# A change to a kernel

A Trainium2 kernel in raw Bass. Each change is traced through the code before it is run; then its result is given, and at the end why.

## The inputs

From the reference program:

~~~python
kernel_name = 'mk_seq_preln_d1_jaxref_r8_549cf1'
_drawn_inputs = setup_inputs
def setup_inputs(seed: int=0):
    np.random.seed(seed)
    _w = jnp.asarray
    def _L0_attn_setup():
        import jax, jax.numpy as jnp
        import numpy as np
        EPS = 1e-05
        HEADS = 16
        DIM_HEAD = 64
        SCALE = DIM_HEAD ** (-0.5)
        def _layernorm(x, g, b):
            mu = jnp.mean(x, axis=-1, keepdims=True)
            var = jnp.var(x, axis=-1, keepdims=True)
            return (x - mu) * jax.lax.rsqrt(var + EPS) * g + b
        key = jax.random.key(seed)
        ks = jax.random.split(key, 4)
        b, n, dim = (2, 256, 128)
        inner = HEADS * DIM_HEAD
        x = jax.random.normal(ks[0], (b, n, dim), dtype=jnp.float32)
        Wq = jax.random.normal(ks[1], (dim, inner), dtype=jnp.float32) * dim ** (-0.5)
        Wkv = jax.random.normal(ks[2], (dim, 2 * DIM_HEAD), dtype=jnp.float32) * dim ** (-0.5)
        Wo = jax.random.normal(ks[3], (inner, dim), dtype=jnp.float32) * inner ** (-0.5)
        return {'x': x, 'ln1_g': jnp.ones((dim,), jnp.float32), 'ln1_b': jnp.zeros((dim,), jnp.float32), 'Wq': Wq, 'Wkv': Wkv, 'Wo': Wo, 'ln2_g': jnp.ones((dim,), jnp.float32), 'ln2_b': jnp.zeros((dim,), jnp.float32)}
    _L0_attn_in = _L0_attn_setup()
    def _L0_ffn_setup():
        import jax, jax.numpy as jnp
        import numpy as np
        H = 128
        F = 512
        E = 8
        TOP_K = 2
        B, S = (1, 256)
        key = jax.random.key(seed)
        k0, k1, k2, k3 = jax.random.split(key, 4)
        hidden_states = jax.random.normal(k0, (B, S, H), dtype=jnp.float32)
        gate_w = jax.random.normal(k1, (E, H), dtype=jnp.float32) * 0.02
        gate_up_w = jax.random.normal(k2, (E, 2 * F, H), dtype=jnp.float32) * 0.02
        down_w = jax.random.normal(k3, (E, H, F), dtype=jnp.float32) * 0.02
        return {'hidden_states': hidden_states, 'gate_w': gate_w, 'gate_up_w': gate_up_w, 'down_w': down_w}
    _L0_ffn_in = _L0_ffn_setup()
    _d = {'L0_attn_x': _L0_attn_in['x'], 'L0_attn_ln1_g': _L0_attn_in['ln1_g'], 'L0_attn_ln1_b': _L0_attn_in['ln1_b'], 'L0_attn_Wq': _L0_attn_in['Wq'], 'L0_attn_Wkv': _L0_attn_in['Wkv'], 'L0_attn_Wo': _L0_attn_in['Wo'], 'L0_attn_ln2_g': _L0_attn_in['ln2_g'], 'L0_attn_ln2_b': _L0_attn_in['ln2_b'], 'L0_ffn_gate_w': _L0_ffn_in['gate_w'], 'L0_ffn_gate_up_w': _L0_ffn_in['gate_up_w'], 'L0_ffn_down_w': _L0_ffn_in['down_w']}
    _x0 = _d['L0_attn_x']
    _d['L0_attn_x'] = jax.random.normal(jax.random.fold_in(jax.random.key(seed), 1), (4, 512, 128), dtype=_x0.dtype)
    del _x0
    return _d
def setup_inputs(seed=0):
    import zlib
    import numpy as np
    out = dict(_drawn_inputs(seed))
    spreads = {'L0_attn_ln1_g': (1.0, 0.2),
     'L0_attn_ln1_b': (0.0, 0.1),
     'L0_attn_ln2_g': (1.0, 0.2),
     'L0_attn_ln2_b': (0.0, 0.1)}
    factors = {'L0_ffn_gate_w': 8.0, 'L0_ffn_gate_up_w': 8.0, 'L0_ffn_down_w': 8.0}
    for name, (base, spread) in spreads.items():
        noise = np.random.default_rng([zlib.crc32(name.encode()), seed]).standard_normal(out[name].shape)
        drawn = base * np.exp(spread * noise) if base else spread * noise
        out[name] = jnp.asarray(drawn.astype(out[name].dtype))
    for name, factor in factors.items():
        out[name] = (out[name] * factor).astype(out[name].dtype)
    return out
~~~

## The kernel

This version passes the check below. Parts that the changes do not touch are left out, as marked.

~~~python
from contextlib import ExitStack
import concourse.bass as bass
from concourse import mybir
F32 = mybir.dt.float32
F32R = mybir.dt.float32r
U32 = mybir.dt.uint32
ALU = mybir.AluOpType
ACT = mybir.ActivationFunctionType
AX_X = mybir.AxisListType.X
P = 128
HEADS = 16
DH = 64
EPS = 1e-5
UH = 8
# ... lines 15 to 21 stand in the diff
    slots, lead = UH * JT, MAX_LEAD
    placed = []
    def place(slot, order, kind, u, a):
        placed.append((slot, order, (kind, u, a)))
    for n, kind in enumerate(IN_STEPS):
        place(FIRST_V_AT if kind in ("V", "VC") else -1000 + n, 4, kind, 0, 0)
        for b in range(1, units // 2):
            place(2 * slots * (b - 1) + IN_AT[n] + (LATER if b == 1 else 0), 4, kind, b, 0)
    for b in range(units // 2 - 1):
        at, lag = (AFTER_AT, 2) if b < units // 2 - 2 else (LATE_AFTER_AT, 0.25)
        for n, kind in enumerate(AFTER_STEPS):
# ... lines 33 to 35 left out
    for pair in range(units * UP):
        u, p = divmod(pair, UP)
        at = (-30, -13, *FIRST_Q_AT)[pair] if pair < 4 else 8 * pair - 19 - lead
# ... lines 39 to 48 left out
    for n, (head, _) in enumerate(shifts(units)):
        place(FIRST_SHIFT_AT[n] if n < 2 else JT * head - lead + 1, 3, "SHIFT", n, 0)
    for u in range(units):
        after = slots * (u + 1)
# ... lines 53 to 69 left out
AFTER_AT = (29, 30, 33, 43, 51, 52, 54, 54, 55, 57, 58, 60, 63, 67, 69, 71, 72, 73)
LATE_AFTER_AT = (29, 30, 33, 41, 45, 47, 48, 48, 49, 50, 52, 53, 54, 55, 56, 58, 59, 60)
# ... lines 72 to 79 left out
FIRST_Q_AT = (-3, 3)
# ... lines 81 to 84 left out
def shifts(units):
    return [(0, 2), (2, 2)] + [(head, 4) for head in range(4, units * UH, 4)]
EXPERTS = 8
# ... lines 88 to 95 stand in the diff
def kernel_body(nc, x, ln1_g, ln1_b, wq, wkv, wo, ln2_g, ln2_b, gate_wT, gate_upT, downT,
                              eye, head_rows, sum_rows, low_parts, lower, out):
    NB, S, D = x.shape
    T = NB * S
    TPB = S // P
    E = gate_wT.shape[1]
    F = gate_upT.shape[2] // 2
    FC = F // P
    UNITS = NB * HEADS // UH
# ... lines 105 to 108 left out
    out_t = out.rearrange("b (p t) d -> b p t d", t=TPB)
    sorted_rows = nc.dram_tensor("sorted_rows", [(E + 1) * T, ROW], F32).ap()
    parts = nc.dram_tensor("parts", [TOP_K * T, P], F32).ap()
# ... lines 112 to 118 stand in the diff
    shift_heads = shifts(UNITS)
    first_heads = [head for head, _ in shift_heads]
    last_unit = UNITS - 1
    with ExitStack() as whole:
        def sb(stack, name, shape, dt=F32):
            return stack.enter_context(nc.sbuf_tensor(name, shape, dt))
        def ps(stack, name, shape):
            return stack.enter_context(nc.psum_tensor(name, shape, F32))
        def sem(name):
            return whole.enter_context(nc.semaphore(name))
# ... lines 129 to 143 left out
        before = sb(whole, "before", [P, P])
        ones = sb(whole, "ones", [P, P])
# ... lines 146 to 164 left out
        place_f = sb(whole, "place_f", [P, TOP_K, TPB])
        place_i = sb(whole, "place_i", [P, TOP_K, TPB], U32)
        more = sb(whole, "more", [P, E])
# ... lines 168 to 180 stand in the diff
        rih = sb(whole, "rih", [P, S], F32R)
        rhl = sb(whole, "rhl", [P, S], F32R)
        low_rows = sb(whole, "low_rows", [P, 1])
# ... lines 184 to 188 left out
        pv_ps = ps(whole, "pv_ps", [P, S])
        sum_ps = ps(whole, "sum_ps", [P, S])
# ... lines 191 to 215 left out
        rows_filled = sem("rows_filled")
        picked_ready = sem("picked_ready")
        rank_mm = sem("rank_mm")
        rank_read = sem("rank_read")
        place_ready = sem("place_ready")
        rows_sent = sem("rows_sent")
# ... lines 222 to 227 stand in the diff
            count["dve"] += 1
            dve.wait_ge(dve_own, count["dve"])
        def link_pool(pool, ins):
            ins.then_inc(pool_own, 1)
            count["pool"] += 1
            pool.wait_ge(pool_own, count["pool"])
# ... lines 234 to 246 left out
        def ln_rsqrt(pool, twice=False):
            scale, add = (1.0 + EPS, EPS * EPS) if twice else (1.0, EPS)
# ... lines 249 to 266 left out
        def after_tensor(pe, kind, b, bank):
# ... lines 268 to 285 left out
            if kind == "RANK":
                pe.wait_ge(picked_ready, b + 1)
                if b == 0:
                    pe.wait_ge(consts_set, 1)
                nc.tensor.matmul(bank[:, 0:TPB * E], before[:, :], picked[:, :, :].rearrange("p t e -> p (t e)"),
# ... lines 291 to 297 stand in the diff
        def after_scalar(act, kind, b, bank):
            if b == LB and kind in ("YT", "YADD", "XNORM"):
                return
            if kind == "YT":
                act.wait_ge(y_turned, b + 1)
                nc.scalar.activation(z[:, :, :], bank[:, :].rearrange("p (t d) -> p t d", d=P),
                                     ACT.Copy).then_inc(z_ready, 1)
            if kind == "YADD":
                ln_apply(act, z, z).then_inc(y_normed, 1)
            if kind == "XNORM":
                if b >= 1:
                    act.wait_ge(x3_turned, b)
                    act.wait_ge(x3_copied, b)
                    act.wait_ge(rows_sent, 16 * TOP_K * TPB * b)
                ln_apply(act, xr[:, 0, :, 0:P], x1[:, b * TPB:(b + 1) * TPB, :]).then_inc(x3_ready, 1)
            if kind == "X3T":
                act.wait_ge(x3_turned, b + 1)
                nc.scalar.activation(x3T[:, :], bank[:, :], ACT.Copy).then_inc(x3T_ready, 1)
                act.wait_ge(x3_ready, b + 1)
                nc.scalar.activation(xr[:, 1, :, 0:P], xr[:, 0, :, 0:P], ACT.Copy).then_inc(x3_copied, 1)
            if kind == "CHOOSE0":
                act.wait_ge(logit_less, b + 1)
                nc.scalar.activation(pr[:, :, :], pr[:, :, :], ACT.Exp).then_inc(prob_exp, 1)
# ... lines 321 to 326 left out
        def after_gpsimd(pool, kind, b):
            if kind in ("YSTAT", "XSTAT"):
                if b == LB:
                    count["ln_pool"] += 1
                    pool.wait_ge(ln_stats, count["ln_pool"])
                    nc.gpsimd.tensor_tensor(rstd[:, :], var_eps[:, :], minus_half[:, :], ALU.pow).then_inc(ln_rstd, 1)
                else:
                    ln_rsqrt(pool)
            if kind == "YADD" and b < LB:
                pool.wait_ge(y_normed, b + 1)
                pool.wait_ge(x1_offset, b + 1)
                tiles = x1[:, b * TPB:(b + 1) * TPB, :]
                link_pool(pool, nc.gpsimd.tensor_tensor(z[:, :, :], z[:, :, :],
                                                        g2[:, :].unsqueeze(1).broadcast_to([P, TPB, P]), ALU.mult))
                nc.gpsimd.tensor_tensor(tiles, tiles, z[:, :, :], ALU.add).then_inc(y_added, 1)
            if kind == "PLACE":
                if b == 0:
                    pool.wait_ge(rows_filled, 16 * FILLS)
                else:
                    pool.wait_ge(rows_sent, 16 * TOP_K * TPB * b)
                link_pool(pool, nc.gpsimd.tensor_copy(xr[:, :, :, P + 1].bitcast(U32), ids[:, b, :, :]))
                pool.wait_ge(place_ready, b + 1)
                pool.wait_ge(x3_copied, b + 1)
        def send_rows(i):
            n, t = divmod(i, TPB)
            nc.gpsimd.indirect_dma_start(
                out=sorted_rows, out_offset=bass.IndirectOffsetOnAxis(ap=place_i[:, n, t:t + 1], axis=0),
                in_=xr[:, n, t, :], in_offset=None, bounds_check=E * T - 1,
                oob_is_err=False).then_inc(rows_sent, 16)
# ... lines 356 to 395 left out
        def after_vector(dve, kind, b, bank):
# ... lines 397 to 451 left out
            if kind == "PLACE":
                dve.wait_ge(rank_mm, b + 1)
                if b == 0:
# ... lines 455 to 461 stand in the diff
                        in1=bank[:, TPB * E:(TPB + 1) * E].unsqueeze(2).broadcast_to([P, E, JS]), op0=ALU.add,
                        op1=ALU.is_lt)
                counted.then_inc(rank_read, 1)
                dve.wait_ge(rank_read, b + 1)
                link(dve, nc.vector.tensor_tensor(of_pick[:, :, :, :], pick[:, :, :, :],
                                                  rank[:, :, :].unsqueeze(1).broadcast_to([P, TOP_K, TPB, E]),
# ... lines 468 to 496 stand in the diff
                link(dve, nc.vector.tensor_tensor(passed[:, 0:count, :], passed[:, 0:count, :],
# ... lines 498 to 516 stand in the diff
            pv_mm raw_ready prob_folded head_sum sum_mm recip_done norm_mm ao_ready
            out_mm""".split()
# ... lines 519 to 532 left out
        def tail_vector(dve, kind, u, a):
# ... lines 534 to 555 left out
        def tail_scalar(act, kind, u, a):
            if kind == "RAW":
                k = u * UP + a
                act.wait_ge(pv_mm, k + 1)
                if k >= RAW_SLOTS:
                    act.wait_ge(ao_ready, k - RAW_SLOTS + 1)
                nc.scalar.activation(raw[:, k % RAW_SLOTS, :], pv_ps[:, :], ACT.Copy).then_inc(raw_ready, 1)
            if kind == "OUT" and (u * UP + a) % PAIRS == PAIRS - 1:
                b = (u * UP + a) // PAIRS
                act.wait_ge(out_mm, PAIRS * (b + 1))
                if b >= 1:
                    act.wait_ge(y_turned, b)
                if b >= 1:
                    act.wait_ge(logit_mm, b)
                nc.scalar.activation(yT[:, :], y_ps[:, :], ACT.Copy).then_inc(y_ready, 1)
# ... lines 571 to 601 left out
        tail_steps = [step for step in steps[last_pv:] if step[0] in ("RAW", "RECIP", "RSPLIT", "NORM", "OUT")]
        assert all(step in tail_steps or step[0] in ("PV", "SUM") for step in steps[last_pv:])
        steps = [step for step in steps if step not in tail_steps]
        with ExitStack() as att:
            q_hl = sb(att, "q_hl", [P, Q_SLOTS, S], F32R)
            q_hm = sb(att, "q_hm", [P, Q_SLOTS, S], F32R)
# ... lines 608 to 620 left out
            wvh = sb(att, "wvh", [P, DH], F32R)
            wvl = sb(att, "wvl", [P, DH], F32R)
            rowmax = sb(att, "rowmax", [P, 2, TPB, 4])
# ... lines 624 to 630 stand in the diff
            hs_raw = prob[:, 1, 1, :].rearrange("p (u n) -> p u n", n=P)
            max_ps = ps(att, "max_ps", [P, 2, S])
# ... lines 633 to 638 stand in the diff
            @block.sync
            def _(sp):
                sp.dma_start(x1[:, 0:TPB, :], x_t[0]).then_inc(x1_in[0], 16)
                for dst, src in ((ident[:, :], eye), (gcol[:, :], ln1_g.rearrange("(p o) -> p o", o=1)),
                                 (bcol[:, :], ln1_b.rearrange("(p o) -> p o", o=1)),
                                 (hs_raw, head_rows), (sumsel[:, :, :], sum_rows), (low_rows[:, :], low_parts)):
                    sp.dma_start(dst, src).then_inc(consts_in, 16)
                sp.dma_start(wk_raw[:, 0:DH], wkv[:, 0:DH]).then_inc(wkv_in, 16)
                sp.dma_start(wk_raw[:, DH:P], wkv[:, 0:DH]).then_inc(wkv_in, 16)
                sp.dma_start(wv_raw, wkv[:, DH:2 * DH]).then_inc(wkv_in, 16)
                sp.dma_start(wq_raw, wq).then_inc(wq_in, 16)
                sp.dma_start(wof[:, :, :], wo.rearrange("(c p) n -> p c n", p=P)).then_inc(wo_in, 16)
                for b in range(1, NB):
                    sp.dma_start(x1[:, b * TPB:(b + 1) * TPB, :], x_t[b]).then_inc(x1_in[b], 16)
                for dst, src in ((g2[:, :], ln2_g.partition_broadcast(P)), (b2[:, :], ln2_b.partition_broadcast(P)),
                                 (gw[:, :], gate_wT), (tri[:, :, :], lower)):
                    sp.dma_start(dst, src).then_inc(consts2_in, 16)
                for kind, u, a in steps:
                    if kind == "SHIFT":
                        head, heads = shift_heads[u]
# ... lines 659 to 675 stand in the diff
                pool.wait_ge(half_set, 1)
                def split(raw_ap, high, low, done):
                    link_pool(pool, nc.gpsimd.tensor_scalar(high, raw_ap, 1.0, 1.0, ALU.mult, ALU.mult))
                    nc.gpsimd.tensor_tensor(low, raw_ap, high.bitcast(F32), ALU.subtract).then_inc(done, 1)
                def set_constants(pool):
                    link_pool(pool, nc.gpsimd.memset(blank[:, :, :], 0.0))
                    nc.gpsimd.memset(blank[:, :, P + 1].bitcast(U32), NOWHERE).then_inc(blank_set, 1)
# ... lines 683 to 741 left out
            def _(dve):
                nc.vector.memset(kly[DH:DH + 1, :, :].bitcast(F32), 1.0).then_inc(ones_set, 1)
                for kind, u, a in steps:
# ... lines 745 to 782 left out
                    if kind == "EXP" and a % JT >= 1 and vector_sums(u * UH + a // JT):
                        head, jt = u * UH + a // JT, a % JT
# ... lines 785 to 798 left out
            def _(act):
                for kind, u, a in steps:
# ... lines 801 to 810 left out
                    if kind == "K":
                        act.wait_ge(k_mm, b + 1)
                        nc.scalar.activation(khh[:, b % 2, :], k_bank(b)[:, :], ACT.Copy).then_inc(kh_ready, 1)
                    if kind == "VC":
                        act.wait_ge(v_mm, b + 1)
                        nc.scalar.activation(v[:, b % 2, :, :], q_ps[:, 0:TPB * DH].rearrange("p (t d) -> p t d", d=DH),
                                             ACT.Copy).then_inc(v_ready, 1)
                    if kind == "SHIFT":
# ... lines 819 to 825 stand in the diff
                        k = u * UP + a
                        act.wait_ge(q_mm, k + 1)
                        if 2 * k >= Q_SLOTS:
                            act.wait_ge(score_mm, (2 * k + 2 - Q_SLOTS) * JT)
                        for hd in range(2):
                            nc.scalar.activation(q_hl[0:DH, (2 * k + hd) % Q_SLOTS, :], q_ps[DH * hd:DH * hd + DH, :],
                                                 ACT.Copy).then_inc(q_hi, 1)
                    if kind == "EXP":
                        k = u * UH * JT + a
                        head, jt = divmod(k, JT)
# ... lines 836 to 852 left out
            def _(pe):
# ... lines 854 to 864 left out
                for kind, u, a in steps:
# ... lines 866 to 904 left out
                    if kind == "SHIFT":
                        head, heads = shift_heads[u]
# ... lines 907 to 913 left out
                    if kind == "EXP":
# ... lines 915 to 917 left out
                            pe.wait_ge(ones_set, 1)
                        if a == 0 and u % 2 == 0:
# ... lines 920 to 926 stand in the diff
                            pe.wait_ge(exp_done, k - 1)
                        keys = slice(jt * P, (jt + 1) * P)
                        slot = k // JT % Q_SLOTS
# ... lines 930 to 934 left out
                    if kind == "PV":
# ... lines 936 to 942 left out
                        for hd in range(2):
                            head = 2 * k + hd
# ... lines 945 to 952 left out
        with ExitStack() as moe:
            GU, DN = 2 * F, FC * P
            wh = sb(moe, "wh", [P, E * GU], F32R)
# ... lines 956 to 994 stand in the diff
                    step = 1
                    if turn in ROW_SENDS:
                        step = 0
                    elif turn >= ROW_SENDS.stop:
# ... lines 999 to 1040 stand in the diff
                    for n in range(TOP_K):
                        sp.dma_start(part_in[:, b, n, :, :], parts[n * T + b * S:n * T + (b + 1) * S, :].rearrange(
                            "(p t) d -> p t d", t=TPB)).then_inc(parts_in[b], 16)
                for b in range(NB):
                    sp.wait_ge(out_ready, b + 1)
                    sp.dma_start(out_t[b], x1[:, b * TPB:(b + 1) * TPB, :]).then_inc(out_sent, 16)
                sp.wait_ge(out_sent, 16 * NB)
            @block2.gpsimd
            def _(pool):
                def send(k):
                    pool.wait_ge(eow_ready, k + 1)
                    nc.gpsimd.indirect_dma_start(
# ... lines 1053 to 1069 stand in the diff
                    for tile in range(results_due(k - 1), results_due(k)):
                        send(tile)
            @block2.vector
            def _(dve):
                def x_low(k):
                    dve.wait_ge(xeh_ready, k + 1)
                    if k >= 2:
                        dve.wait_ge(up_mm, k - 1)
                    nc.vector.tensor_tensor(xel[:, k % 2, :], xt_ps[:, :], xeh[:, k % 2, :].bitcast(F32),
                                            ALU.subtract).then_inc(xel_ready, 1)
                def hidden(k):
                    dve.wait_ge(gelu_done, k + 1)
                    dve.wait_ge(up_mm, k + 1)
                    if k >= 2:
                        dve.wait_ge(ht_mm, k - 1)
                    nc.vector.tensor_tensor(ha[:, k % 2, :], up_ps[:, k % 2, :], gl[:, k % 2, :],
# ... lines 1086 to 1111 stand in the diff
                    tiles = x1[:, b * TPB:(b + 1) * TPB, :]
                    dve.wait_ge(parts_in[b], 32)
                    link(dve, nc.vector.tensor_tensor(tiles, tiles, part_in[:, b, 0, :, :], ALU.add))
                    nc.vector.tensor_tensor(tiles, tiles, part_in[:, b, 1, :, :], ALU.add).then_inc(out_ready, 1)
            @block2.scalar
            def _(act):
# ... lines 1118 to 1129 stand in the diff
                        act.wait_ge(ha_ready, k - 1)
                    nc.scalar.activation(gl[:, k % 2, :], gate_ps[:, k % 2, :], ACT.Gelu).then_inc(gelu_done, 1)
                def take_turned(k):
                    act.wait_ge(ht_mm, k + 1)
# ... lines 1134 to 1151 stand in the diff
                    if k < NT:
# ... lines 1153 to 1171 stand in the diff
                def turn_hidden(k):
                    pe.wait_ge(ha_ready, k + 1)
                    if k >= 1:
                        pe.wait_ge(ht_ready, k)
                    for c in range(FC):
                        part = slice(c * P, (c + 1) * P)
                        last = nc.tensor.transpose(ht_ps[:, part], ha[:, k % 2, part], ident[:, :])
                    last.then_inc(ht_mm, 1)
                def down(k):
                    pe.wait_ge(ht_ready, k + 1)
                    if k >= 1:
                        pe.wait_ge(eow_ready, k)
                    for c in range(FC):
                        last = nc.tensor.matmul(down_ps[:, :], ht[:, k % 2, c * P:(c + 1) * P],
                                                wd[:, weights(k, DN, c * P, P)], start=c == 0, stop=c == FC - 1)
                    last.then_inc(down_mm, 1)
                def between_step(kind):
                    if kind in ("X3T", "LOGIT", "RANK"):
# ... lines 1190 to 1220 stand in the diff
                    if k == 2:
# ... lines 1222 to 1229 stand in the diff
    head_rows = np.zeros((P, UP, P), np.float32)
    for i in range(UH):
        for part in range(2):
# ... lines 1233 to 1237 left out
    for rest in (0, 2):
# ... lines 1239 to 1268 left out
~~~

## The check

Each version is built for the chip and then run in the instruction-level simulator with its race detector on. The run must end, and the outputs must be finite and agree with the reference within bounds. A version can fail by a data race, a semaphore race, a deadlock, NaN or inf, wrong values, a read of memory that it has not written, or a refusal by the build. The simulator fills memory that was never written with NaN and refuses most reads of bytes that still belong to an earlier tile.

## Change 1, to the kernel above

~~~diff
--- before.py
+++ after.py
@@ -15,7 +15,7 @@
 UP = UH // 2
 JT = 4
 TOP_K = 2
-Q_SLOTS = 12
+Q_SLOTS = 10
 SUM_SLOTS = 6
 RAW_SLOTS = 5
 def attention_schedule(units):
@@ -88,8 +88,10 @@
 SLOT = P
 ROW = P + 2
 NOWHERE = 1 << 20
-FIRST_TILES = 17
-EARLY_WEIGHTS = 6
+LIST_TILES = (9, 8)
+FIRST_TILES = sum(LIST_TILES)
+RAW_TILES = LIST_TILES[0]
+EARLY_ROWS = 2
 EARLY_SENDS = 4
 AFTER_STEPS = ("YT", "YSTAT", "YADD", "XSTAT", "XNORM", "X3T", "LOGIT", "CHOOSE0", "CHOOSE1", "CHOOSE2",
                "CHOOSE3", "CHOOSE4", "CHOOSE5", "RANK", "PLACE", "LIST0", "LIST1", "LIST2")
@@ -112,7 +114,8 @@
     NT = (TOP_K * T + E * (SLOT - 1)) // SLOT
     REST = NT - FIRST_TILES
     JS = T // SLOT
-    assert FIRST_TILES * SLOT < TOP_K * (NB - 1) * S - E * (SLOT - 1) + SLOT
+    for count, batches in ((LIST_TILES[0], NB - 2), (FIRST_TILES, NB - 1)):
+        assert count * SLOT < TOP_K * batches * S - E * (SLOT - 1) + SLOT
     LB = NB - 1
     FILLS = (E + 1) * T // S
     steps = attention_schedule(UNITS)
@@ -168,13 +171,14 @@
         more_upto = sb(whole, "more_upto", [P, E])
         begun = sb(whole, "begun", [P, E + 1])
         turned_from = sb(whole, "turned_from", [P, E])
+        taken = sb(whole, "taken", [P, E])
         passed = sb(whole, "passed", [P, REST, E])
         tile_e = sb(whole, "tile_e", [P, REST])
         tile_j = sb(whole, "tile_j", [P, REST])
         tile_at = sb(whole, "tile_at", [P, 2, NT], U32)
         steps_more = sb(whole, "steps_more", [P, E, JS])
-        raw_early = sb(whole, "raw_early", [P, EARLY_WEIGHTS * 2 * F])
-        raw_w = [raw_early[:, n * 2 * F:(n + 1) * 2 * F] for n in range(EARLY_WEIGHTS)]
+        raw_w = sb(whole, "raw_w", [P, E * 2 * F])
+        xs_early = sb(whole, "xs_early", [P, EARLY_ROWS, ROW])
         psums = sb(whole, "psums", [P, SUM_SLOTS, S])
         sumsel = sb(whole, "sumsel", [P, 3, 32])
         headsel = sb(whole, "headsel", [P, UP, P], F32R)
@@ -222,6 +226,7 @@
         tiles_ready = sem("tiles_ready")
         w_in = [sem(f"w_in{e}") for e in range(E)]
         down_mm = sem("down_mm")
+        xs_in = [sem(f"xs_in{k}") for k in range(NT)]
         count = {"dve": 0, "pool": 0, "ln": 0, "ln_pool": 0, "ln_dve": 0}
         def link(dve, ins):
             ins.then_inc(dve_own, 1)
@@ -291,7 +296,7 @@
                                  start=True, stop=False)
                 last = nc.tensor.matmul(bank[:, 0:TPB * E], ones[:, :],
                                         upto[:, 0:TPB, :].rearrange("p t e -> p (t e)"), start=False, stop=True)
-                if b >= LB - 1:
+                if b >= LB - 2:
                     last = nc.tensor.matmul(bank[:, TPB * E:(TPB + 1) * E], ones[:, :], upto[:, TPB, :], start=True,
                                             stop=True)
                 last.then_inc(rank_mm, 1)
@@ -455,7 +460,7 @@
                     dve.wait_ge(consts_set, 1)
                 counted = nc.vector.tensor_tensor(rank[:, :, :], bank[:, 0:TPB * E].rearrange("p (t e) -> p t e", e=E),
                                                   bases[:, :].unsqueeze(1).broadcast_to([P, TPB, E]), ALU.add)
-                if b >= LB - 1:
+                if b >= LB - 2:
                     link(dve, counted)
                     counted = nc.vector.scalar_tensor_tensor(
                         out=steps_more[:, :, :], in0=steps_of[:, :, :], scalar=float(SLOT - 1 if b < LB else 0),
@@ -468,29 +473,30 @@
                                                   ALU.mult))
                 link(dve, nc.vector.tensor_reduce(place_f[:, :, :], of_pick[:, :, :, :], AX_X, ALU.add))
                 nc.vector.tensor_copy(place_i[:, :, :], place_f[:, :, :]).then_inc(place_ready, 1)
-            if kind in ("LIST0", "LIST1", "LIST2") and b >= LB - 1:
-                list_tiles(dve, kind, b == LB)
-        def list_tiles(dve, kind, rest):
-            count = REST if rest else FIRST_TILES
+            if kind in ("LIST0", "LIST1", "LIST2") and b >= LB - 2:
+                list_tiles(dve, kind, b - (LB - 2))
+        def list_tiles(dve, kind, n):
+            first = sum(LIST_TILES[:n])
+            rest = n == len(LIST_TILES)
+            count = REST if rest else LIST_TILES[n]
             links = [P, count, E]
             if kind == "LIST0":
                 link(dve, nc.vector.tensor_reduce(more[:, :], steps_more[:, :, :], AX_X, ALU.add))
-                if rest:
+                if n:
                     link(dve, nc.vector.tensor_tensor(more[:, :], more[:, :], begun[:, 0:E], ALU.subtract))
                 other = more[:, :].unsqueeze(1).broadcast_to([P, E, E])
                 link(dve, nc.vector.tensor_tensor(cmp[:, 0, :, :], other, tri[:, :, :], ALU.mult))
                 link(dve, nc.vector.tensor_reduce(more_upto[:, :], cmp[:, 0, :, :], AX_X, ALU.add))
                 if not rest:
-                    link(dve, nc.vector.tensor_scalar(turned_from[:, :], more_upto[:, :], -1.0, float(FIRST_TILES), ALU.mult,
-                                                      ALU.add))
-                    link(dve, nc.vector.scalar_tensor_tensor(out=begun[:, 0:E], in0=turned_from[:, :], scalar=0.0,
+                    link(dve, nc.vector.tensor_scalar(taken[:, :], more_upto[:, :], -1.0, float(count), ALU.mult, ALU.add))
+                    link(dve, nc.vector.scalar_tensor_tensor(out=taken[:, :], in0=taken[:, :], scalar=0.0,
                                                              in1=more[:, :], op0=ALU.max, op1=ALU.min))
                 link(dve, nc.vector.tensor_tensor(more_upto[:, :], more_upto[:, :], more[:, :], ALU.add))
             if kind == "LIST1":
                 link(dve, nc.vector.tensor_tensor(passed[:, 0:count, :], more_upto[:, :].unsqueeze(1).broadcast_to(links),
                                                   places[:, 0:count].unsqueeze(2).broadcast_to(links), ALU.is_le))
                 link(dve, nc.vector.tensor_reduce(tile_e[:, 0:count], passed[:, 0:count, :], AX_X, ALU.add))
-                if rest:
+                if n:
                     link(dve, nc.vector.tensor_tensor(turned_from[:, :], begun[:, 1:E + 1], begun[:, 0:E], ALU.subtract))
                     link(dve, nc.vector.tensor_tensor(more[:, :], more[:, :], turned_from[:, :], ALU.subtract))
             if kind == "LIST2":
@@ -498,19 +504,24 @@
                                                   more[:, :].unsqueeze(1).broadcast_to(links), ALU.mult))
                 link(dve, nc.vector.tensor_reduce(tile_j[:, 0:count], passed[:, 0:count, :], AX_X, ALU.add))
                 link(dve, nc.vector.tensor_tensor(tile_j[:, 0:count], places[:, 0:count], tile_j[:, 0:count], ALU.subtract))
-                if rest:
+                if n:
                     link(dve, nc.vector.tensor_tensor(tile_j[:, 0:count], tile_j[:, 0:count],
                                                       begun[:, 0:1].broadcast_to([P, count]), ALU.add))
+                if not rest:
+                    link(dve, nc.vector.tensor_tensor(begun[:, 0:E], begun[:, 0:E], taken[:, :], ALU.add))
                 link(dve, nc.vector.tensor_scalar(tile_j[:, 0:count], tile_j[:, 0:count], float(JS - 1), float(SLOT), ALU.min,
                                                   ALU.mult))
                 link(dve, nc.vector.scalar_tensor_tensor(out=tile_j[:, 0:count], in0=tile_e[:, 0:count], scalar=float(T),
                                                          in1=tile_j[:, 0:count], op0=ALU.mult, op1=ALU.add))
                 link(dve, nc.vector.tensor_scalar(tile_e[:, 0:count], tile_e[:, 0:count], float(E - 1), None, ALU.min))
-                at = slice(FIRST_TILES, NT) if rest else slice(0, FIRST_TILES)
+                at = slice(first, first + count)
                 nc.vector.tensor_copy(tile_at[:, 0, at], tile_e[:, 0:count])
                 nc.vector.tensor_copy(tile_at[:, 1, at], tile_j[:, 0:count]).then_inc(tiles_ready, 1)
         def load_gate_up(sp, e):
-            sp.dma_start(raw_w[e][:, 0:2 * F], gate_upT[e]).then_inc(w_in[e], 16)
+            sp.dma_start(raw_w[:, e * 2 * F:(e + 1) * 2 * F], gate_upT[e]).then_inc(w_in[e], 16)
+        def load_rows(sp, k, dst):
+            at = sp.value_load(tile_at[0:1, 1, k:k + 1], min_val=0, max_val=(E + 1) * T - SLOT)
+            sp.dma_start(dst, sorted_rows[bass.ds(at, SLOT), :]).then_inc(xs_in[k], 16)
         names = """wkv_in wq_in wo_in ones_set wkv_split wq_split headsel_set
             x_turned xnT_sb xh_ready xl_ready k_mm kh_ready kl_ready v_mm v_ready
             q_mm q_hi q_lo q_top max_mm max_done shift_mm mrow_ready score_mm exp_done
@@ -624,7 +635,7 @@
             mrow = sb(att, "mrow", [4, 2, S], F32R)
             prob = sb(att, "prob", [P, 4, JT, S])
             fold = sb(att, "fold", [P, 2, S])
-            blank = sb(att, "blank", [P, TPB, ROW])
+            blank = raw_w[:, 0:TPB * ROW].rearrange("p (t c) -> p t c", c=ROW)
             wq_raw = prob[:, 0, 0:2, :].rearrange("p a s -> p (a s)")
             wk_raw = prob[:, 1, 0, 0:P]
             wv_raw = prob[:, 1, 0, P:P + DH]
@@ -633,6 +644,8 @@
             s_ps = ps(att, "s_ps", [P, 2, S])
             blank_set = sem("blank_set")
             mrow_in = [sem(f"mrow_in{n}") for n in range(2)]
+            def rows_came(eng, n):
+                eng.wait_ge(mrow_in[n % 2], 16 * sum(heads // 2 for _, heads in shift_heads[n % 2:n + 1:2]))
             def k_bank(b):
                 return pv_ps if b == 0 else q_ps
             block = att.enter_context(nc.Block())
@@ -659,17 +672,23 @@
                         sp.wait_ge(mrow_ready, u + 1)
                         if head >= Q_SLOTS:
                             sp.wait_ge(score_mm, (head + heads - Q_SLOTS) * JT)
-                        slot = head % Q_SLOTS
-                        sp.dma_start(q_hm[DH:DH + 1, slot:slot + heads, :].bitcast(F32),
-                                     mrow[0:heads, u % 2, :].bitcast(F32)).then_inc(mrow_in[u % 2], 16)
+                        for h in range(0, heads, 2):
+                            slot = (head + h) % Q_SLOTS
+                            sp.dma_start(q_hm[DH:DH + 1, slot:slot + 2, :].bitcast(F32),
+                                         mrow[h:h + 2, u % 2, :].bitcast(F32)).then_inc(mrow_in[u % 2], 16)
                         if u == 0:
                             sp.wait_ge(blank_set, 1)
                         for n in range(4 * u, min(4 * u + 4, FILLS)):
                             sp.dma_start(sorted_rows[n * S:(n + 1) * S, :].rearrange("(p r) c -> p r c", r=TPB),
                                          blank[:, :, :]).then_inc(rows_filled, 16)
                     if kind == "V" and u == NB - 1:
-                        for e in range(EARLY_WEIGHTS):
+                        sp.wait_ge(rows_filled, 16 * FILLS)
+                        for e in range(E):
                             load_gate_up(sp, e)
+                sp.wait_ge(tiles_ready, 1)
+                sp.wait_ge(rows_sent, 16 * TOP_K * TPB * (LB - 1))
+                for k in range(EARLY_ROWS):
+                    load_rows(sp, k, xs_early[:, k, :])
             @block.gpsimd
             def _(pool):
                 nc.gpsimd.memset(minus_half[:, :], -0.5).then_inc(half_set, 1)
@@ -819,7 +838,7 @@
                         heads = shift_heads[u][1]
                         act.wait_ge(shift_mm, u + 1)
                         if u >= 2:
-                            act.wait_ge(mrow_in[u % 2], 16 * (u // 2))
+                            rows_came(act, u - 2)
                         nc.scalar.activation(mrow[0:heads, u % 2, :], q_ps[0:heads, :], ACT.Copy,
                                              scale=-1.0).then_inc(mrow_ready, 1)
                     if kind == "QHI":
@@ -920,7 +939,7 @@
                             pe.wait_ge(kl_ready, b + 1)
                         if jt == 0 and k // JT in first_heads:
                             n = first_heads.index(k // JT)
-                            pe.wait_ge(mrow_in[n % 2], 16 * (n // 2 + 1))
+                            rows_came(pe, n)
                         if a % (2 * JT) == 0:
                             pe.wait_ge(q_top, u * UP + i // 2 + 1)
                         if k >= 2:
@@ -956,39 +975,46 @@
             wl = sb(moe, "wl", [P, E * GU], F32R)
             wd = sb(moe, "wd", [P, E * DN])
             EOW = 16
-            xs_first = sb(moe, "xs_first", [P, FIRST_TILES, ROW])
+            xs_first = sb(moe, "xs_first", [P, FIRST_TILES - EARLY_ROWS, ROW])
             xeh = sb(moe, "xeh", [P, 2, P], F32R)
             xel = sb(moe, "xel", [P, 2, P], F32R)
+            xe = sb(moe, "xe", [P, 2, P])
             gl = sb(moe, "gl", [P, 2, F])
             ha = sb(moe, "ha", [P, 2, F])
             ht = sb(moe, "ht", [P, 2, F])
-            raw_w.extend(sb(moe, f"raw_w{n}", [P, GU])[:, :] for n in range(EARLY_WEIGHTS, E))
+            spare = sb(moe, "spare", [P, 1])
             xs_rest = psums[:, :, :].rearrange("p k c -> p (k c)")[:, 0:REST * ROW].rearrange("p (k c) -> p k c", c=ROW)
             eow = raw[:, :, :].rearrange("p k c -> p (k c)")[:, 0:EOW * P].rearrange("p (k c) -> p k c", c=P)
-            part_in = raw_early[:, 0:NB * TOP_K * S].rearrange("p (b n t d) -> p b n t d", b=NB, n=TOP_K, t=TPB)
+            part_in = raw_w[:, 0:NB * TOP_K * S].rearrange("p (b n t d) -> p b n t d", b=NB, n=TOP_K, t=TPB)
             gate_ps = ps(moe, "gate_ps", [P, 2, F])
             up_ps = ps(moe, "up_ps", [P, 2, F])
             ht_ps = q_ps
-            down_ps = sum_ps[:, 0:P]
             xt_ps = pv_ps[:, 0:P]
+            down_ps = pv_ps[:, P:2 * P]
             bank = y_ps
             def rows(k):
-                return xs_first[:, k, :] if k < FIRST_TILES else xs_rest[:, k - FIRST_TILES, :]
-            names = """wh_ready wl_ready wd_in xt_mm xeh_ready xel_ready gate_mm up_mm gelu_done ha_ready ht_mm ht_ready
-                eow_ready out_ready out_sent wl_pool""".split()
-            (wh_ready, wl_ready, wd_in, xt_mm, xeh_ready, xel_ready, gate_mm, up_mm, gelu_done, ha_ready, ht_mm, ht_ready,
-             eow_ready, out_ready, out_sent, wl_pool) = [sem(n) for n in names]
-            xs_in = [sem(f"xs_in{k}") for k in range(NT)]
+                if k < EARLY_ROWS:
+                    return xs_early[:, k, :]
+                return xs_first[:, k - EARLY_ROWS, :] if k < FIRST_TILES else xs_rest[:, k - FIRST_TILES, :]
+            names = """wh_ready wd_in xt_mm xeh_ready xel_ready gate_mm up_mm gelu_done ha_ready ht_mm ht_ready
+                eow_ready out_ready out_sent wl_ready""".split()
+            (wh_ready, wd_in, xt_mm, xeh_ready, xel_ready, gate_mm, up_mm, gelu_done, ha_ready, ht_mm, ht_ready,
+             eow_ready, out_ready, out_sent, wl_ready) = [sem(n) for n in names]
             parts_sent = [sem(f"parts_sent{n}") for n in range(EOW)]
             parts_in = [sem(f"parts_in{b}") for b in range(NB)]
-            BETWEEN = {"YADD": 0, "XSTAT": 1, "XNORM": 2, "X3T": 3, "LOGIT": 3, "CHOOSE0": 3, "CHOOSE1": 4, "CHOOSE2": 4, "CHOOSE3": 5,
-                       "CHOOSE4": 5, "RANK": 6, "CHOOSE5": 6, "PLACE": 6, "LIST0": 7, "LIST1": 8, "LIST2": 9}
-            BEFORE = [kind for kind in AFTER_STEPS if kind not in BETWEEN]
-            SEND_AT = 7
+            TAIL = {("NORM", 0): 1, ("NORM", 1): 1, ("OUT", 0): 1, ("NORM", 2): 2, ("OUT", 1): 2, ("NORM", 3): 2, ("OUT", 2): 2,
+                    ("OUT", 3): 3}
+            BETWEEN = {"YT": 3, "YSTAT": 3, "YADD": 4, "XSTAT": 4, "XNORM": 5, "X3T": 5, "LOGIT": 5, "CHOOSE0": 5, "CHOOSE1": 6,
+                       "CHOOSE2": 6, "CHOOSE3": 7, "CHOOSE4": 7, "RANK": 8, "CHOOSE5": 8, "PLACE": 8, "LIST0": 9, "LIST1": 10,
+                       "LIST2": 11}
+            SEND_AT = 9
             ROW_SENDS = range(SEND_AT, SEND_AT + TOP_K * TPB * 2 // 3 + 1)
             assert SEND_AT > BETWEEN["PLACE"] and EOW >= TOP_K * TPB + 4
+            BEHIND = ("YT", "LOGIT")
             def between(k):
-                return [kind for kind in AFTER_STEPS if BETWEEN.get(kind) == k]
+                return [kind for kind in AFTER_STEPS if BETWEEN[kind] == k]
+            def tail(k, kinds):
+                return [step for step in tail_steps if step[0] in kinds and TAIL.get((step[0], step[2]), 0) == k]
             def results_due(k):
                 due = 0
                 for turn in range(3, k + 1):
@@ -999,42 +1025,31 @@
                         step = 1 + (turn - ROW_SENDS.stop) % 2
                     due = min(due + step, turn - 2, NT)
                 return due
-            POOL_LOW = (0, 1, 2, 3)
-            VECTOR_LOW = tuple(e for e in range(E) if e not in POOL_LOW)
-            def low_gate_up(eng, e, done, pieces=1):
+            def low_gate_up(eng, e, pieces=1):
                 eng.wait_ge(wh_ready, e + 1)
                 for n in range(pieces):
-                    part = slice(n * GU // pieces, (n + 1) * GU // pieces)
-                    cols = slice(e * GU + part.start, e * GU + part.stop)
-                    last = eng.tensor_tensor(wl[:, cols], raw_w[e][:, part], wh[:, cols].bitcast(F32), ALU.subtract)
-                last.then_inc(done, 1)
+                    cols = slice(e * GU + n * GU // pieces, e * GU + (n + 1) * GU // pieces)
+                    last = eng.tensor_tensor(wl[:, cols], raw_w[:, cols], wh[:, cols].bitcast(F32), ALU.subtract)
+                last.then_inc(wl_ready, 1)
             def sent(eng, k):
                 eng.wait_ge(parts_sent[k % EOW], 16 * (k // EOW + 1))
             block2 = moe.enter_context(nc.Block())
             @block2.sync
             def _(sp):
-                def load_rows(k):
-                    at = sp.value_load(tile_at[0:1, 1, k:k + 1], min_val=0, max_val=(E + 1) * T - SLOT)
-                    sp.dma_start(rows(k), sorted_rows[bass.ds(at, SLOT), :]).then_inc(xs_in[k], 16)
                 def load_down(e):
                     sp.dma_start(wd[:, e * DN:(e + 1) * DN].rearrange("p (c n) -> p c n", n=P),
                                  downT[e].rearrange("(c p) n -> p c n", p=P)).then_inc(wd_in, 16)
-                for e in range(EARLY_WEIGHTS, E):
-                    load_gate_up(sp, e)
-                for e in range(E // 2):
-                    load_down(e)
-                sp.wait_ge(tiles_ready, 1)
-                sp.wait_ge(rows_sent, 16 * TOP_K * TPB * LB)
-                for k in range(3):
-                    load_rows(k)
-                for e in range(E // 2, E):
-                    load_down(e)
-                for k in range(3, FIRST_TILES):
-                    load_rows(k)
-                sp.wait_ge(tiles_ready, 2)
-                sp.wait_ge(rows_sent, 16 * TOP_K * TPB * NB)
-                for k in range(FIRST_TILES, NT):
-                    load_rows(k)
+                for k in range(EARLY_ROWS, LIST_TILES[0]):
+                    if k - EARLY_ROWS < E // 2:
+                        load_down(2 * (k - EARLY_ROWS))
+                        load_down(2 * (k - EARLY_ROWS) + 1)
+                    load_rows(sp, k, rows(k))
+                for n, batches in ((1, NB - 1), (2, NB)):
+                    first = sum(LIST_TILES[:n])
+                    sp.wait_ge(tiles_ready, n + 1)
+                    sp.wait_ge(rows_sent, 16 * TOP_K * TPB * batches)
+                    for k in range(first, first + LIST_TILES[n] if n == 1 else NT):
+                        load_rows(sp, k, rows(k))
                 for k in range(NT - EOW, NT):
                     sent(sp, k)
                 for b in range(NB):
@@ -1053,17 +1068,15 @@
                         out=parts, out_offset=bass.IndirectOffsetOnAxis(ap=rows(k)[:, P + 1:P + 2].bitcast(U32), axis=0),
                         in_=eow[:, k % EOW, :], in_offset=None, bounds_check=TOP_K * T - 1,
                         oob_is_err=False).then_inc(parts_sent[k % EOW], 16)
-                for i in range(EARLY_SENDS, TOP_K * TPB):
-                    send_rows(i)
-                for e in POOL_LOW:
-                    low_gate_up(pool, e, wl_pool, 2)
-                for kind in BEFORE:
-                    after_gpsimd(pool, kind, LB)
                 for k in range(NT + 3):
+                    if k >= 3:
+                        pool.wait_ge(eow_ready, k - 2)
+                    if EARLY_SENDS + k < TOP_K * TPB:
+                        send_rows(EARLY_SENDS + k)
                     for kind in between(k):
                         after_gpsimd(pool, kind, LB)
-                    if k >= 3:
-                        pool.wait_ge(eow_ready, k - 2)
+                    if k < E:
+                        low_gate_up(pool, k, 2)
                     if k in ROW_SENDS:
                         for i in range((3 * (k - SEND_AT) + 1) // 2, min((3 * (k - SEND_AT) + 4) // 2, TOP_K * TPB)):
                             send_rows(i)
@@ -1086,26 +1099,23 @@
                                             ALU.mult).then_inc(ha_ready, 1)
                 def weigh(k):
                     dve.wait_ge(down_mm, k + 1)
+                    if k == 0:
+                        dve.wait_ge(ao_ready, UNITS * UP)
                     if k >= EOW:
                         sent(dve, k - EOW)
                     nc.vector.tensor_scalar(eow[:, k % EOW, :], down_ps[:, :], rows(k)[:, P:P + 1], None,
                                             ALU.mult).then_inc(eow_ready, 1)
-                for step in tail_steps:
+                for step in tail(0, ("RECIP", "RSPLIT")):
                     tail_vector(dve, *step)
-                for e in VECTOR_LOW[:3]:
-                    low_gate_up(dve, e, wl_ready)
-                for e in VECTOR_LOW[3:]:
-                    low_gate_up(dve, e, wl_ready)
-                x_low(0)
-                for kind in BEFORE:
-                    after_vector(dve, kind, LB, bank)
                 for k in range(NT + 3):
                     if 0 <= k - 3:
                         weigh(k - 3)
-                    if k + 1 < NT:
+                    if RAW_TILES <= k + 1 < NT:
                         x_low(k + 1)
                     if k < NT:
                         hidden(k)
+                    for step in tail(k, ("NORM",)):
+                        tail_vector(dve, *step)
                     for kind in between(k):
                         after_vector(dve, kind, LB, bank)
                 for b in range(NB):
@@ -1118,12 +1128,13 @@
                 def high_weights(e):
                     gate_up = slice(e * GU, (e + 1) * GU)
                     act.wait_ge(w_in[e], 16)
-                    nc.scalar.activation(wh[:, gate_up], raw_w[e][:, 0:GU], ACT.Copy).then_inc(wh_ready, 1)
+                    nc.scalar.activation(wh[:, gate_up], raw_w[:, gate_up], ACT.Copy).then_inc(wh_ready, 1)
                 def x_high(k):
                     act.wait_ge(xt_mm, k + 1)
                     if k >= 2:
                         act.wait_ge(up_mm, k - 1)
-                    nc.scalar.activation(xeh[:, k % 2, :], xt_ps[:, :], ACT.Copy).then_inc(xeh_ready, 1)
+                    nc.scalar.activation((xe if k < RAW_TILES else xeh)[:, k % 2, :], xt_ps[:, :],
+                                         ACT.Copy).then_inc(xeh_ready, 1)
                 def gelu(k):
                     act.wait_ge(gate_mm, k + 1)
                     if k >= 2:
@@ -1134,18 +1145,10 @@
                     if k >= 2:
                         act.wait_ge(down_mm, k - 1)
                     nc.scalar.activation(ht[:, k % 2, :], ht_ps[:, :], ACT.Copy).then_inc(ht_ready, 1)
-                for step in tail_steps:
-                    if step[0] == "RAW":
-                        tail_scalar(act, *step)
-                for e in range(E):
-                    high_weights(e)
-                nc.scalar.activation(gl[:, 0, 0:1], ones[:, 0:1], ACT.Gelu)
-                for step in tail_steps:
-                    if step[0] == "OUT":
-                        tail_scalar(act, *step)
+                for step in tail(0, ("RAW",)):
+                    tail_scalar(act, *step)
                 x_high(0)
-                for kind in BEFORE:
-                    after_scalar(act, kind, LB, bank)
+                nc.scalar.activation(spare[:, :], ones[:, 0:1], ACT.Gelu)
                 for k in range(NT + 3):
                     if k + 1 < NT:
                         x_high(k + 1)
@@ -1153,19 +1156,29 @@
                         gelu(k)
                     if 0 <= k - 1 < NT:
                         take_turned(k - 1)
+                    for step in tail(k, ("OUT",)):
+                        tail_scalar(act, *step)
                     for kind in between(k):
                         after_scalar(act, kind, LB, bank)
+                    if k < E:
+                        high_weights(k)
             @block2.tensor
             def _(pe):
                 def turn_in(k):
+                    if k == 0:
+                        pe.wait_ge(raw_ready, UNITS * UP)
+                    elif k <= RAW_TILES:
+                        pe.wait_ge(xeh_ready, k)
+                    else:
+                        pe.wait_ge(xel_ready, k - RAW_TILES)
                     pe.wait_ge(xs_in[k], 16)
-                    if k >= 1:
-                        pe.wait_ge(xel_ready, k)
                     nc.tensor.transpose(xt_ps[:, :], rows(k)[:, 0:P], ident[:, :]).then_inc(xt_mm, 1)
                 def weights(k, of_each, first, width):
                     return bass.ds(tile_expert[k] * of_each + first, width)
                 def times(dst, k, first):
                     cols = weights(k, GU, first, F)
+                    if k < RAW_TILES:
+                        return nc.tensor.matmul(dst, xe[:, k % 2, :], raw_w[:, cols], start=True, stop=True)
                     nc.tensor.matmul(dst, xeh[:, k % 2, :], wh[:, cols], start=True, stop=False)
                     nc.tensor.matmul(dst, xeh[:, k % 2, :], wl[:, cols], start=False, stop=False)
                     return nc.tensor.matmul(dst, xel[:, k % 2, :], wh[:, cols], start=False, stop=True)
@@ -1190,31 +1203,33 @@
                         pe.wait_ge(*after_bank_read({"X3T": "YT", "LOGIT": "X3T", "RANK": "LOGIT"}[kind], LB))
                     after_tensor(pe, kind, LB, bank)
                 tile_expert = []
-                for step in tail_steps:
-                    tail_tensor(pe, *step)
-                pe.wait_ge(raw_ready, UNITS * UP)
                 turn_in(0)
-                for kind in BEFORE:
-                    between_step(kind)
                 for k in range(NT + 2):
                     if k + 1 < NT:
                         turn_in(k + 1)
                     if k < NT:
-                        if k in (0, FIRST_TILES):
-                            pe.wait_ge(tiles_ready, 1 if k == 0 else 2)
+                        if k in (LIST_TILES[0], FIRST_TILES):
+                            pe.wait_ge(tiles_ready, 2 if k < FIRST_TILES else 3)
                         tile_expert.append(pe.value_load(tile_at[0:1, 0, k:k + 1], min_val=0, max_val=E - 1))
                         if k == 0:
-                            pe.wait_ge(wl_ready, len(VECTOR_LOW))
-                            pe.wait_ge(wl_pool, len(POOL_LOW))
-                        pe.wait_ge(xel_ready, k + 1)
+                            for e in range(E):
+                                pe.wait_ge(w_in[e], 16)
+                        if k == RAW_TILES:
+                            pe.wait_ge(wl_ready, E)
+                        if k < RAW_TILES:
+                            pe.wait_ge(xeh_ready, k + 1)
+                        else:
+                            pe.wait_ge(xel_ready, k + 1 - RAW_TILES)
                         if k >= 2:
                             pe.wait_ge(gelu_done, k - 1)
                         times(gate_ps[:, k % 2, :], k, 0).then_inc(gate_mm, 1)
                         if k >= 2:
                             pe.wait_ge(ha_ready, k - 1)
                         times(up_ps[:, k % 2, :], k, F).then_inc(up_mm, 1)
+                    for step in tail(k, ("NORM", "OUT")):
+                        tail_tensor(pe, *step)
                     for kind in between(k):
-                        if kind != "LOGIT":
+                        if kind not in BEHIND:
                             between_step(kind)
                     if 0 <= k - 1 < NT:
                         turn_hidden(k - 1)
@@ -1222,8 +1237,9 @@
                         pe.wait_ge(wd_in, 16 * E)
                     if 0 <= k - 2:
                         down(k - 2)
-                    if "LOGIT" in between(k):
-                        between_step("LOGIT")
+                    for kind in between(k):
+                        if kind in BEHIND:
+                            between_step(kind)
 def constants():
     import numpy as np
     eye = np.eye(P, dtype=np.float32)
~~~

### Trace

1. Hunks in order.
- `Q_SLOTS` goes 12→10, which shrinks `q_hl` and `q_hm`.
- `LIST_TILES=(9,8)`, `RAW_TILES=9`, `EARLY_ROWS=2`; the assert now runs twice.
- New `taken`, `raw_w` [P,8192] and `xs_early`; the `xs_in` semaphores are made earlier.
- The totals matmul of RANK, the `steps_more` part of PLACE and LIST start at `b >= LB-2`; `list_tiles` makes three lists and accumulates `begun`.
- `load_rows` is shared; `blank` aliases `raw_w`; `rows_came` is new.
- The SHIFT DMA is split in pairs; all eight weights load after `rows_filled`; two early row loads.
- MoE block: `xe`, `spare`, and `down_ps = pv_ps[:, P:2 * P]` beside `xt_ps = pv_ps[:, 0:P]`.
- TAIL and BETWEEN are rescheduled; all `wl` work moves to GpSimd; the loops of all five queues are reordered.

2. Constants. NB=4, S=512, T=2048, TPB=4, E=8, F=512, NT=(4096+1016)//128=39, REST=22, LB=3, FILLS=36, UNITS=8. The asserts give 1152 < 2048−1016+128=1160 and 2176 < 3072−888=2184. Both hold.

3. SBUF growth per partition, in bytes.
- Whole scope: `raw_w` +8192, `xs_early` +1040, `taken` +32, total +9264.
- Attention: two Q buffers −8192 and `blank` −2080, so net −1008.
- MoE: two `raw_w{n}` −8192, `xs_first` −1040, `xe` +1024, `spare` +4, so net about +1060.
- The totals cannot be formed from the printed lines. PSUM allocation is unchanged, and no tensor is added there.

4. `rows_came`. The shifts are (0,2), (2,2), (4,4), (8,4), and so on.
- n=0 waits 16 and n=1 waits 16.
- n=2 takes `shift_heads[0:3:2]`, 1+2 DMAs, and waits 48. n=3 also waits 48; n=4 waits 80.
- Can DMAs of shift n+2 fill the count of shift n? They need `mrow_ready` n+3, whose activation waits `rows_came(act, u - 2)` first. Each wait therefore equals everything issued on that semaphore.
- Slots: head 8 with h=0 gives 8:10, and h=2 gives 0:2, so no slice passes 10.
- Head 8 is below `Q_SLOTS`, so `if head >= Q_SLOTS` skips the `score_mm` wait. Heads 10 and 11 nevertheless overwrite row DH of slots 0:2, which heads 0 and 1 read.
- An indirect order may exist: shift 3 needs maxima of heads 10 and 11, whose QHI (k=5) waits `score_mm >= (12-10)*4 = 8`. That would cover heads 0 and 1 through `mrow_ready`. The max chain is left out, so this stays likely closed and unproved.

5. `blank` inside `raw_w`. GpSimd memsets columns 0:520, and the fills wait `blank_set`. Weight loads wait `rows_filled >= 576`, which needs all 36 fills issued: SHIFT 0 to 8, head 32. Step V of batch 3 sits at 2·32·2+`IN_AT`, at least slot 128 for a non-negative offset. SHIFT 8 sits at 4·28−lead+1, below 113 (n=8 is head 28, since n=2 is head 4). The fills come first unless `IN_AT` is strongly negative; it is left out.

6. `begun`. For n=0, LIST2 now reads `begun[:, 0:E]` before adding `taken`. The old code wrote it first and read `begun[:, 1:E + 1]`, so column E had an initialiser. Whether that memset covers all nine columns is in lines left out.

7. Early rows. SP waits `tiles_ready >= 1` and `rows_sent >= 16·8·2 = 256`, batches 0 and 1. XNORM of batch 2 waits for the same 256 before any further send, so the count is unambiguous. PE's `value_load(tile_at...)` at k=0 lost its own wait, but the block boundary and `xs_in[0]` follow `tiles_ready`.

8. `xe` and `raw_w` as fp32 matmul operands are legal; `down` uses fp32 `ht` and `wd` likewise.
- `xe[k%2]` is written by `x_high(k)` after `up_mm >= k-1` and read after `xeh_ready >= k+1`.
- `xel_ready` counts from tile 9: `turn_in(10)` waits 1, and tile 9 waits 9+1−9=1. These agree.
- `part_in` over `raw_w` is loaded after the last 16 sends. Those tiles needed `wl_ready >= 8` and come behind PE's raw matmuls of tiles 0 to 8, so the raw reads are finished.

9. The PSUM placement. `pv_ps` is [128, 512] fp32, 2048 bytes per partition, exactly one bank. `xt_ps` is bytes 0–511 and `down_ps` bytes 512–1023 of it, on all four quadrants. Before, `down_ps` lay in `sum_ps`, another tensor. The Trainium skill, "PSUM — Partial Sum Buffer", states that two engines on one bank and quadrant at once collide even at disjoint columns, read against read included. Are the users of the two halves ordered?

10. PE trip k issues `turn_in(k+1)`, gate, up, `turn_hidden(k-1)`, `down(k-2)`.
- DVE `weigh(j)` reads `down_ps` after `down_mm >= j+1`.
- Trip 2 ends with `down(0)`, raising `down_mm` to 1. DVE trip 3 opens with `weigh(0)`.
- PE trip 3 opens with `turn_in(4)`, which waits only `pe.wait_ge(xeh_ready, k)` = 4 and `xs_in[4]`.
- `xeh_ready` reached 4 with `x_high(3)`, issued before `gelu(2)`, and it carries nothing of `eow_ready`.
- The first PE wait on `eow_ready >= 1` is in `down(1)`, at the end of trip 3.
- So the transpose writes the bank while `weigh(0)` may be reading it. Both stand behind `down(0)`: `weigh(0)` through `down_mm`, the transpose only by its place in PE's queue. Nothing orders them.

11. ACT `x_high(4)` reads `xt_ps` after `xt_mm >= 5` and `up_mm >= 3`. Neither follows `weigh(0)`, so an ACT read can meet a DVE read in the same bank. The pattern repeats on trips 4 to 8.

12. Middle trip, k=20. `turn_in(21)` waits `xel_ready >= 12`, from `x_low(20)` in DVE trip 19, after `weigh(16)`. `weigh(17)` follows `down(17)` from PE trip 19 and is concurrent with `turn_in(21)`. The last such pair is `turn_in(38)` with `weigh(34)`. The gap is on every trip from 3 to 37.

13. Accumulation. The four `down` matmuls are consecutive with `start=c == 0`, and no transpose comes between them. Clearing the written-bits leaves the data, so values survive in the absence of a collision.

14. Remaining places.
- `weigh(0)` waits `ao_ready >= 32` for the `raw` alias. The NORMs run in DVE trips 1 and 2, ahead of it in the queue.
- NORM on PE in trip 1 needs RECIP and RSPLIT, issued before the DVE loop, so no cycle is visible.
- GpSimd `low_gate_up(k)` waits `high_weights(k)` at the end of ACT trip k. YSTAT on GpSimd is in trip 3, after `wh_ready >= 3` from ACT trip 2, so it does not block.
- The dummy Gelu now writes `spare`, which nothing reads.
- `tail_tensor`, `tail_vector` and the PE side of YT are left out, so banks used by NORM cannot be checked.

15. Weighing. The missing order in steps 10 to 12 is shown by printed lines and holds on every schedule, from tile 0 on. The `q_hm` slot reuse, the `begun` initialiser and the SBUF total are open but rest on unseen lines, and they rank below it. The forecast is a PSUM bank conflict in `pv_ps` between `turn_in(4)` and `weigh(0)`, reported as a data race.

Verdict before the run: it fails with a data race (chance of passing: 14 in 100).

### Result

The version failed with a data race.

~~~text
PsumBankConflict: PSUM bank conflict (core 0): DVE READ(pv_ps) and the earlier PE WRITE(pv_ps) both use PSUM bank 1, partitions 0-31, and nothing orders them: the earlier instruction is PE instruction #1458 and engine DVE is only synchronized with PE instructions through #1457.
Prior Instruction I-7442 :  PE Matmult wait:S[xs_in4]>=16 out=[dt.float32@pv_ps_set:[[512, 128], [1, 128]]] in=[dt.float32@ident_set:[[128, 128], [1, 128]], dt.float32@xs_first_set+260:[[1950, 128], [1, 128]]] start_tensor_calc=True stop_tensor_calc=True is_transpose=True tile_size=(128, 128) tile_position=(0, 0)  update:S[xt_mm]++1
Current Instruction I-6422 : DVE TensorScalarPtr wait:S[ao_ready]>=32 out=[dt.float32@raw_set:[[2560, 128], [1, 128]]] in=[dt.float32@pv_ps_set+128:[[512, 128], [1, 128]], dt.float32@xs_early_set+128:[[260, 128], [1, 1]]] op0=AluOpType.mult reverse0=False op1=AluOpType.bypass reverse1=False apply_transpose=False is_tensor_scalar_addr=False is_scalar_tensor_tensor=False is_tensor_tensor_scan=False negate_second_output=False  update:S[eow_ready]++1
~~~

## Trying a fix

Steps 9 to 12 found this fault. I-6422 is `weigh(0)`, reading `pv_ps_set+128` as `down_ps`; I-7442, PE #1458, is `turn_in(4)`, writing the `xt_ps` half of bank 1. DVE knows PE only through #1457, `down(0)`. Separate banks cure both the PE and the ACT overlap on every trip.

~~~diff
--- before.py
+++ after.py
@@ -991,5 +991,5 @@
             ht_ps = q_ps
             xt_ps = pv_ps[:, 0:P]
-            down_ps = pv_ps[:, P:2 * P]
+            down_ps = sum_ps[:, 0:P]
             bank = y_ps
             def rows(k):
@@ -1193,4 +1193,6 @@
                 def down(k):
                     pe.wait_ge(ht_ready, k + 1)
+                    if k == 0:
+                        pe.wait_ge(ao_ready, UNITS * UP)
                     if k >= 1:
                         pe.wait_ge(eow_ready, k)
~~~

`down_ps` leaves the bank of `xt_ps`, and `eow_ready` already orders later `down` writes after `weigh`. The tail's NORM likely still reads `sum_ps` in DVE trips 1 and 2, so `down(0)` waits for `ao_ready` 32. PE issues every NORM before it, in trips 1 and 2, so no cycle is visible. PSUM space is unchanged. The left-out tail lines, the `q_hm` reuse and a fault hidden later in the run remain the risks. Chance of passing: 76 in 100.

The patched version passed the check.

The run confirms that moving `down_ps` to `sum_ps` clears the reported conflict, and the check finds no second fault behind it; the patched version was not run on a chip. The patch cures the fault. It gives up the shared `pv_ps` placement, and `down(0)` can no longer start before the last NORM. That NORM uses `sum_ps` is a guess at left-out lines, and no run tested the new wait alone. The `ao_ready` wait kept in `weigh(0)` is now implied through `down_mm`.

## Why change 1 failed

The rule is in the Trainium skill, "PSUM — Partial Sum Buffer": two engines on one bank and quadrant need an order even at disjoint columns. Before the change `down_ps` lay in `sum_ps`, a separate tensor, and that kept the two streams apart. A chip would be harmed when the two overlap: the same page reports `PSUM_COLLISION`, status 1004, and mostly wrong data for the reader.

The trace in hindsight. The forecast was right. Steps 9 and 10 decided it and named the reported pair, `turn_in(4)` against `weigh(0)`.

Step 5 is false in "SHIFT 0 to 8, head 32": shift 8 is head 28, as the same step says later, and its slot count uses 28.

Steps 4 (`q_hm` slots 0:2 for heads 10 and 11), 5 (`IN_AT`), 6 (`begun`) and 14 rested in part on left-out lines. The patched version leaves the lines of these steps as they were and adds a second `ao_ready` wait, in `down(0)`. It passed the check, so the simulator raises none of the others. The ACT and DVE pair of step 11 was not reported and disappears with the bank move.

To carry over. When a PSUM view is moved into a tensor that already holds another live view, check whether both fall in one 2 KiB bank. If so, every cross-engine pair of their accesses in the same quadrant needs a semaphore order, however disjoint the columns.
